# Autocorrelation mixing, causal latent attention, and a top-one mixture of experts

A Trainium2 kernel in raw Bass, and a series of changes to it. Each change is traced through the code, then its result is given.

The kernel mixes each of eight batches by autocorrelation delays, runs causal latent attention, and sends each token through one of four experts. `steps` drives a software pipeline over batches, in which one step does work for several batches and double buffers are picked by `par`. Pool scatters each batch's `rows` into `sorted_rows` at the row numbers in `pos`. `slots` then walks 19 tiles of sorted rows through a ring of `RING3` buffers, with hidden layers in `PS` banks 1 to 4, outputs in banks 5 and 6, and a scatter of `fin` to `out`. Counting semaphores order the engines and the transfers.

## The inputs

The reference program's inputs, by name, type and shape:

~~~text
x: float32 [8, 256, 128]
ctx_1024: float32 [8, 64, 128]
L0_xattn_Wq: float32 [128, 128]
L0_xattn_bq: float32 [128]
L0_xattn_Wk: float32 [128, 128]
L0_xattn_bk: float32 [128]
L0_xattn_Wv: float32 [128, 128]
L0_xattn_bv: float32 [128]
L0_xattn_Wo: float32 [128, 128]
L0_xattn_bo: float32 [128]
L0_ffn_norm1_w: float32 [128]
L0_ffn_norm2_w: float32 [128]
L0_ffn_Wq: float32 [128, 128]
L0_ffn_Wdkv: float32 [64, 128]
L0_ffn_Wuk: float32 [128, 64]
L0_ffn_Wuv: float32 [128, 64]
L0_ffn_Wo: float32 [128, 128]
L0_ffn_ln_g: float32 [64]
L0_ffn_ln_b: float32 [64]
L0_ffn_gate_w: float32 [4, 128]
L0_ffn_gate_b: float32 [4]
L0_ffn_W1: float32 [4, 512, 128]
L0_ffn_b1: float32 [4, 512]
L0_ffn_W2: float32 [4, 128, 512]
L0_ffn_b2: float32 [4, 128]
~~~

## The kernel

This version passes the check below. Parts that the changes do not touch are left out, as marked.

~~~python
from contextlib import ExitStack
import concourse.bass as bass
import numpy as np
from concourse import mybir
F32 = mybir.dt.float32
F16 = mybir.dt.float16
BF16 = mybir.dt.bfloat16
I32 = mybir.dt.int32
ALU = mybir.AluOpType
ACT = mybir.ActivationFunctionType
AX_X = mybir.AxisListType.X
P = 128
B, T, D = 8, 256, 128
S = 64
TT = T // P
NT = B * TT
PAIRS = B // 2
LN_EPS, RMS_EPS = 1e-5, 1e-6
TOPK = 11
WARM = 8
GAIN = 64.0
LOWEST = -3.0e38
WKT, WVT, WQB, WO, BKV, CTX, BO = 0, 128, 256, 385, 513, 515, 1027
PACK1 = BO + D
H, DH, L = 16, 8, 64
SCALE = float(DH) ** -0.5
SROWS = 4 * DH + 1
RING = 4
CHUNK = 2 * (T + P)
UNITS = H // 2
MAXU = 3 * H // 4
WQ, WQR, WDKV, WOF, N1, N2, ROPE = 0, 128, 256, 320, 448, 449, 450
WUK, WUKR, WUV, LNG, LNB = 962, 1090, 1218, 1346, 1347
PACK2 = 1348
E, HID = 4, 512
HK = HID // P
REGION = TT * B + 1
SLOTS = NT + E - 1
RING3 = 4
ROW = 2 * D + 1
NOWHERE = 2 * NT * P
# ... lines 42 to 45 left out
def build(nc, x, pack1, dft_x, dft_k, inv, pack2, pack3, pack4, sorted_rows, out):
    with ExitStack() as ctx:
        def sb(name, shape, dt=F32):
            return ctx.enter_context(nc.sbuf_tensor(name, shape, dt))
        def sem(name):
            return ctx.enter_context(nc.semaphore(name))
        PS = ctx.enter_context(nc.psum_tensor("PS", [P, 8, 512], F32))
        X = sb("X", [P, NT, D])
        XB = sb("XB", [P, NT, D])
        XN = sb("XN", [P, NT, D])
# ... lines 56 to 78 left out
        def tiles(a, par, g):
            return a[:].rearrange("p (g a c h) d -> p g c a (h d)", a=2, c=2, h=TT)[:, g, par]
# ... lines 81 to 111 left out
        EX = [PS[:, 2 * n:2 * n + 2, :].rearrange("p a b -> p (a b)") for n in range(2)]
        AV = PS[:, 6, :]
        def blocks(a, first):
            return bass.AP(a.tensor, a.offset + first, [list(a.ap[0]), [P * H // 2, 2 * TT], [P + DH, H // 2], [1, DH]])
        MISC = PS[:, 7, :]
        def tile_of(a, b, t=0, n=1):
            return a[:].rearrange("p n d -> p (n d)")[:, bass.ds(b * T + t * P, n * P)]
# ... lines 119 to 155 left out
        late, used = vst[:].rearrange("p a t h c -> p (a t h c)"), 0
        def view(*shape):
            nonlocal used
            n = int(np.prod(shape))
            used += n
            names = "abc"[:len(shape)]
            dims = {c: m for c, m in zip(names, shape)}
            return late[:, used - n:used].rearrange(f"p ({' '.join(names)}) -> p {' '.join(names)}", **dims)
        srt = view(RING3, ROW)
        hT3, res, fin = view(2, HK, P), view(2, D), view(2, D)
        where = sb("where", [P, 2], I32)
        w3_in, w3_ok, w4_in, w4_ok, blank_ok = (sem(n) for n in ("w3_in", "w3_ok", "w4_in", "w4_ok", "blank_ok"))
        ssq_ok, sqe_ok, rr_ok, xs_ok, rows_ok, logit_ok, choice, hit_ok, place_pe, place_ok, pos_ok, cum_ok = (
            sem(n) for n in ("ssq_ok", "sqe_ok", "rr_ok", "xs_ok", "rows_ok", "logit_ok", "choice", "hit_ok",
                             "place_pe", "place_ok", "pos_ok", "cum_ok"))
        sent, pad_in = [sem("sent0"), sem("sent1")], sem("pad_in")
        total_pe, table, slots_ok = sem("total_pe"), sem("table"), sem("slots_ok")
# ... lines 173 to 203 left out
        block = ctx.enter_context(nc.Block())
        def table_of(eng, table, first, n, most):
            return nc.values_load_multi_w_load_instructions(
                table[0:1, bass.ds(first, n)], engines=[eng.engine], min_val=0, max_val=most,
                skip_runtime_bounds_check_because="the table's entries are made from counts of tokens")[1]
        def hidden_tile(c):
            return w3[:, W1:W1 + E * HID].rearrange("p (e c k) -> p e c k", e=E, c=HK)[:, :, c]
        def by_expert(a):
            return a[:].rearrange("p (e k) -> p e k", e=E)
        def group(q, ahead):
            return RING3 + ahead if not isinstance(q, int) or q == 0 else SLOTS % RING3
        def later(s, n):
            return not isinstance(s, int) or s + n < SLOTS
        def has(b):
            return not isinstance(b, int) or 0 <= b < B
        def steps(eng, first, last):
            for i in range(first, 2):
                yield i, i % 2
            with eng.Fori(1, 3) as pair:
                yield 2 * pair, 0
                yield 2 * pair + 1, 1
            for i in range(6, last + 1):
                yield i, i % 2
        def slots(eng):
            for k in range(RING3):
                yield 0, k
            with eng.Fori(1, SLOTS // RING3) as q:
                for k in range(RING3):
                    yield q, k
            for k in range(SLOTS % RING3):
                yield SLOTS // RING3, k
        def early(i):
            return isinstance(i, int) and i < 0
        def wait(eng, s, value):
            if not isinstance(value, int) or value > 0:
                eng.wait_ge(s, value)
        def settle(eng, b):
            if not isinstance(b, int):
                eng.sem_inc(settled, 1)
        def stack(sp, b, par):
            wait(sp, sc_pe, UNITS * (b - 1))
            settle(sp, b)
            for n, done, dst in ((0, q_ok, qs), (1, k_ok, ks)):
                sp.wait_ge(done, b + 1)
                settle(sp, b)
                for c in range(4):
                    part = c // 2 if n == 0 else c % 2
                    sp.dma_start(dst[DH * c:DH * c + DH, par, :, :], parts[:, n, part, :]).then_inc(stack_in, 16)
        def m_row(sp, b, par, half):
            sp.wait_ge(m_neg, 2 * b + half + 1)
            settle(sp, b)
            wait(sp, sc_pe, UNITS * (b - 1))
            settle(sp, b)
            sp.dma_start(qs[4 * DH:SROWS, par, 8 * half:8 * half + 8, :], mneg[:, half, :]).then_inc(m_in[half], 16)
        def pad(eng, half):
            eng.wait_ge(slots_ok, 1)
            for at in table_of(eng, pad_at, half * E // 2, E // 2, (REGION * E - 1) * P):
                eng.dma_start(sorted_rows[bass.ds(at, P)], blank[:]).then_inc(pad_in, 16)
        @block.sync
        def _(sp):
# ... lines 264 to 300 left out
        def negate(act, b, half):
            act.wait_ge(m_pe, 2 * b + half + 1)
            wait(act, m_in[half], 16 * b)
            act.activation(mneg[:, half, :], MISC[0:H // 2, 0:T], ACT.Copy, scale=-1.0).then_inc(m_neg, 1)
        def high_half(act, b, n, total, high):
            act.wait_ge(total, b + 1)
            wait(act, stack_in, 128 * b)
            act.activation(parts[:, n, 0, :], qk[:], ACT.Copy).then_inc(high, 1)
        def scaled(act, b):
            act.wait_ge(nbias_ok, b + 1)
            wait(act, prep_pe, 6 * b - 5)
            settle(act, b)
            for t in range(TT):
                act.activation(hs[:, t, :], tile_of(X, b, t), ACT.Identity, bias=nbias[:, 1, t:t + 1],
                               scale=ars[:, 1, t:t + 1]).then_inc(hs_ok, 1)
# ... lines 316 to 335 left out
        def _(act):
# ... lines 337 to 359 left out
            for i, par in steps(act, -2, 9):
                for u in range(UNITS):
# ... lines 362 to 367 left out
                    if u == 0 and has(i - 2):
# ... lines 369 to 372 left out
                        for t in range(TT):
                            act.activation(rows[:, par, t, 0:D], tile_of(XN, b, t), ACT.Copy,
                                           scale=rr[:, t:t + 1]).then_inc(rows_ok, 1)
                    if u == 1 and has(i):
                        negate(act, i, 1)
# ... lines 378 to 397 left out
                    if u == (6 if has(i) else 1) and has(i - 1):
                        b = i - 1
                        act.wait_ge(x2_ok, b + 1)
                        wait(act, sqe_ok, b)
                        settle(act, b)
# ... lines 403 to 405 left out
            pad(act, 1)
            def high_features(s, par):
                act.wait_ge(yT_pe, s + 1)
                wait(act, hid_pe, 2 * s - 2)
                act.activation(yh[:, par, :], PS[:, 0, 0:P], ACT.Copy).then_inc(yh_ok, 1)
            def relus(s, par, at):
                act.wait_ge(hid_pe, 2 * s + 1)
                wait(act, out_pe, s - 1)
                settle(act, s)
                for c in range(HK // 2):
                    act.activation(hT3[:, par, c], PS[:, 1 + 2 * par, P * c:P * c + P], ACT.Relu,
                                   bias=w3[:, B1:B1 + E * HK][:, bass.ds(at, HK)][:, c:c + 1]).then_inc(relu_ok[0], 1)
            act.wait_ge(slots_ok, 4)
            columns = table_of(act, slot_h, 0, 1, HK * (E - 1))
            for s in range(3):
                high_features(s, s % 2)
            relus(0, 0, columns[0])
            for q, k in slots(act):
                s, par = RING3 * q + k, k % 2
                if k == 0:
                    columns = table_of(act, slot_h, RING3 * q, group(q, 1), HK * (E - 1))
                if later(s, 1):
                    relus(s + 1, 1 - par, columns[k + 1])
                if later(s, 3):
                    high_features(s + 3, 1 - par)
        def mask(pool, n, u):
            p = probs[:, u % RING, :]
            pool.wait_ge(exp_ok, n + 1)
            settle(pool, n)
            for blocks in (p[:, 0:2 * T].rearrange("p (h q) -> p h q", h=2)[:, :, 0:P],
                           p[:, 2 * T:CHUNK].rearrange("p (h q) -> p h q", h=2)):
                pool.affine_select(out=blocks, in_=blocks, compare_op=ALU.is_ge, fill=0.0, base=0,
                                   pattern=[[0, 2], [1, P]], channel_multiplier=-1).then_inc(mask_ok, 1)
        @block.gpsimd
        def _(pool):
# ... lines 441 to 456 left out
            for c in range(4):
                pool.wait_ge(stats_b, 4 * (c + 1))
                pool.tensor_scalar(rstd[:, 4 * c:4 * c + 4, 0:1], mv[:, 4 * c:4 * c + 4, 1:2], 1e-5, None,
                                   ALU.add).then_inc(var_eps, 1)
                pool.wait_ge(var_eps, c + 1)
                pool.tensor_tensor(rstd[:, 4 * c:4 * c + 4, 1:2], rstd[:, 4 * c:4 * c + 4, 0:1],
                                   half[:, 0:4].rearrange("p (a b) -> p a b", b=1), ALU.pow).then_inc(rstd_ok, 1)
            pool.wait_ge(w1_in, 16)
            for c in range(4):
                pool.wait_ge(x_in[c], 16)
                for t in range(4 * c, 4 * c + 4):
                    pool.tensor_tensor(XB[:, t, :], X[:, t, :], w1[:, BO:BO + D], ALU.add).then_inc(xb_ok, 1)
            pool.memset(tri[:], 1.0).then_inc(w4_ok, 1)
            pool.memset(onesb[:], 1.0).then_inc(w4_ok, 1)
# ... lines 471 to 477 left out
            pool.wait_ge(w3_in, 16)
            pool.tensor_copy(blank[:, 2 * D:ROW], w3[:, TOKEN + NT:TOKEN + NT + 1]).then_inc(blank_ok, 1)
            pool.tensor_scalar(w3[:, W1:W1 + E * HID], w3[:, W1:W1 + E * HID], w2[:, N2:N2 + 1], GAIN,
                               ALU.mult, ALU.mult).then_inc(w3_ok, 1)
            pool.tensor_scalar(w3[:, B1:B1 + E * HK], w3[:, B1:B1 + E * HK], GAIN, None, ALU.mult).then_inc(w3_ok, 1)
            pool.wait_ge(w4_in, 16)
            gate = w4[:, GATE:GATE + E * D].rearrange("p (e d) -> p e d", e=E)
            pool.tensor_tensor(gate, gate, w4[:, N2ROW:N2ROW + D].rearrange("p (e d) -> p e d", e=1).broadcast_to(
                [P, E, D]), ALU.mult).then_inc(w4_ok, 1)
            for c in range(HK):
                pool.wait_ge(w1_halves, HK + c)
                pool.tensor_tensor(by_expert(w1l[c]), hidden_tile(c), by_expert(w1h[c]), ALU.subtract).then_inc(
                    w1_halves, 1)
            for i, par in steps(pool, -2, 9):
                for u in range(UNITS):
                    if has(i):
                        mask(pool, UNITS * i + u, u)
                    if (u == 0 and has(i + 2) and not (early(i) and has(i + 1))) or (u == 3 and early(i) and not has(i + 1)):
# ... lines 496 to 499 left out
                        settle(pool, b)
                        pool.tensor_scalar(aeps[:, 0, :], amv[:, :, 1], LN_EPS, None, ALU.add).then_inc(a_eps, 1)
                        pool.tensor_scalar(aeps[:, 1, :], amv[:, :, 1], 1.0 + RMS_EPS, LN_EPS * RMS_EPS,
                                           ALU.mult, ALU.add).then_inc(a_eps, 1)
                        pool.wait_ge(a_eps, 2 * b + 2)
                        pool.tensor_tensor(ars[:], aeps[:], half[:, 0:2 * TT].rearrange("p (a b) -> p a b", b=TT),
                                           ALU.pow).then_inc(a_rstd, 1)
                    if u == 4 and has(i + 2):
# ... lines 508 to 510 left out
                        settle(pool, b)
                        pool.tensor_scalar(leps[:], lmv[:, :, 1], LN_EPS, None, ALU.add).then_inc(l_eps, 1)
                        pool.wait_ge(l_eps, b + 1)
                        pool.tensor_tensor(lrs[:], leps[:], half[:, 0:TT], ALU.pow).then_inc(l_rstd, 1)
                    if u == (7 if has(i) else 0) and has(i - 1):
                        b = i - 1
                        pool.wait_ge(ssq_ok, TT * b + TT)
                        wait(pool, rr_ok, b)
                        settle(pool, b)
                        pool.tensor_scalar(sqe[:], ssq[:], 1.0 / D, RMS_EPS, ALU.mult, ALU.add).then_inc(sqe_ok, 1)
                        pool.wait_ge(sqe_ok, b + 1)
                        wait(pool, rows_ok, TT * b)
                        settle(pool, b)
                        pool.tensor_tensor(rr[:], sqe[:], half[:, 0:TT], ALU.pow).then_inc(rr_ok, 1)
                    if u == (7 if has(i) else 0) and has(i - 1):
                        b, n = i - 1, 1 - par
                        pool.wait_ge(x2_ok, b + 1)
                        wait(pool, sent[n], 16 * (b - n))
                        settle(pool, b)
                        for t in range(TT):
                            pool.tensor_tensor(rows[:, n, t, D:2 * D], tile_of(X, b, t), tile_of(XN, b, t),
                                               ALU.add).then_inc(xs_ok, 1)
                        pool.tensor_copy(rows[:, n, :, 2 * D], w3[:, bass.ds(TT * b + TOKEN, TT)]).then_inc(xs_ok, 1)
                    if u == (6 if has(i) else 4) and has(i - 2):
                        b = i - 2
                        pool.wait_ge(pos_ok, b + 1)
                        pool.wait_ge(xs_ok, (TT + 1) * (b + 1))
                        settle(pool, b)
                        for t in range(TT):
                            pool.indirect_dma_start(sorted_rows, bass.IndirectOffsetOnAxis(ap=pos[:, par, t:t + 1], axis=0),
                                                    rows[:, par, t, :], None).then_inc(sent[par], 16)
            pool.wait_ge(slots_ok, 4)
            def residual(q, k):
                s, par = RING3 * q + k, k % 2
                at = pool.value_load(slot_b[0:1, bass.ds(s, 1)], min_val=0, max_val=D * (E - 1))
                pool.wait_ge(srt_in[k], 16 * (q + 1))
                wait(pool, fin_ok, s - 1)
                settle(pool, s)
                pool.tensor_tensor(res[:, par, :], srt[:, k, D:2 * D], w4[:, B2:B2 + E * D][:, bass.ds(at, D)],
                                   ALU.add).then_inc(res_ok, 1)
            residual(0, 0)
            for q, k in slots(pool):
                s, par = RING3 * q + k, k % 2
                if not isinstance(s, int) or s + 1 < SLOTS:
                    residual(q + (k + 1) // RING3, (k + 1) % RING3)
                pool.wait_ge(fin_ok, s + 1)
                settle(pool, s)
                pool.indirect_dma_start(out.rearrange("b t d -> (b t) d"),
                                        bass.IndirectOffsetOnAxis(ap=where[:, par:par + 1], axis=0), fin[:, par, :],
                                        None, bounds_check=NT * P - 1, oob_is_err=False).then_inc(put[par], 16)
        def scores(pe, b, par, u):
            n = UNITS * b + u
            if u == 0:
                pe.wait_ge(m_in[0], 16 * (b + 1))
            if u == 4:
                pe.wait_ge(m_in[1], 16 * (b + 1))
            wait(pe, exp_ok, n - 1)
            for j in range(2):
                pe.matmul(EX[u % 2][:, T * j:T * j + T], ks[:, par, 2 * u + j, 0:P],
                          qs[:, par, 2 * u + j, :], start=True, stop=True)
            for j in range(2):
                ins = pe.matmul(EX[u % 2][:, 2 * T + P * j:2 * T + P * j + P], ks[:, par, 2 * u + j, P:T],
                                qs[:, par, 2 * u + j, P:T], start=True, stop=True)
            ins.then_inc(sc_pe, 1)
        def weigh(pe, b, par, u):
            n = UNITS * b + u
# ... lines 577 to 580 left out
            for j in range(2):
# ... lines 582 to 585 left out
                ins = pe.matmul(out[:, P:T], vst[:, par, 1, h, :], probs[:, u % RING, 2 * T + P * j:2 * T + P * j + P],
                                start=False, stop=(h % 8 == 7), skip_group_check=True)
            ins.then_inc(av_pe, 1)
        def maxima(pe, b, par, v):
            n = MAXU * b + v
# ... lines 591 to 653 left out
        def values(pe, b):
            pe.wait_ge(k_tmp, b + 1)
            wait(pe, m_neg, 2 * b)
            for t in range(TT):
                ins = pe.matmul(MISC[:, P * t:P * t + P], latT[:, P * t:P * t + P], w2[0:L, WUV:WUV + P],
                                start=True, stop=True)
            ins.then_inc(prep_pe, 1)
# ... lines 661 to 696 left out
        def _(pe):
# ... lines 698 to 783 left out
            pe.matmul(MISC[:, 0:E], onesb[:], cum[:], start=True, stop=True).then_inc(total_pe, 1)
            def turn_rows(q, k):
                s = RING3 * q + k
                pe.wait_ge(srt_in[k], 16 * (q + 1))
                wait(pe, yl_ok, s)
                pe.transpose(PS[:, 0, 0:P], srt[:, k, 0:D], ident[:]).then_inc(yT_pe, 1)
            def hidden(s, par, c, at):
                o = PS[:, 1 + 2 * par + c // 2, P * (c % 2):P * (c % 2) + P]
                high, low = w1h[c][:, bass.ds(at, P)], w1l[c][:, bass.ds(at, P)]
                pe.matmul(o, high, yh[:, par, :], start=True, stop=False)
                pe.matmul(o, high, yl[:, par, :], start=False, stop=False)
                ins = pe.matmul(o, low, yh[:, par, :], start=False, stop=True)
                if c % 2:
                    ins.then_inc(hid_pe, 1)
            pe.wait_ge(slots_ok, 4)
            pe.wait_ge(w1_halves, 2 * HK)
            pe.wait_ge(second_in, 16 * HK)
            weights = table_of(pe, slot_b, 0, 2, D * (E - 1))
            for s in range(3):
                turn_rows(0, s)
            for s in range(2):
                pe.wait_ge(yl_ok, s + 1)
                for c in range(HK):
                    hidden(s, s, c, weights[s])
            for q, k in slots(pe):
                s, par = RING3 * q + k, k % 2
                if k == 0:
                    weights = table_of(pe, slot_b, RING3 * q, group(q, 2), D * (E - 1))
                pe.wait_ge(relu_ok[0], 2 * s + 2)
                pe.wait_ge(relu_ok[1], 2 * s + 2)
                wait(pe, fin_ok, s - 1)
                if later(s, 2):
                    pe.wait_ge(yl_ok, s + 3)
                if later(s, 3):
                    turn_rows(q + (k + 3) // RING3, (k + 3) % RING3)
                for c in range(HK):
                    ins = pe.matmul(PS[:, 5 + par, 0:D], hT3[:, par, c], second[c][:, bass.ds(weights[k], D)],
                                    start=(c == 0), stop=(c == HK - 1))
                    if c == HK - 1:
                        ins.then_inc(out_pe, 1)
                    if later(s, 2):
                        hidden(s + 2, par, c, weights[k + 2])
        def norm(dve, c):
            dve.wait_ge(rstd_ok, c + 1)
            for t in range(4 * c, 4 * c + 4):
                dve.tensor_scalar(XN[:, t, :], X[:, t, :], mv[:, t, 0:1], rstd[:, t, 1:2],
                                  ALU.subtract, ALU.mult).then_inc(xn_ok, 1)
        def rotate(dve, b, filled, tmp, total):
            dve.wait_ge(prep_pe, filled)
            dve.tensor_tensor(rope[:], MISC, w2[:, ROPE:ROPE + 512], ALU.mult).then_inc(tmp, 1)
            dve.wait_ge(tmp, b + 1)
            dve.tensor_tensor(qk[:], rope[:, 0:T], rope[:, T:2 * T], ALU.add).then_inc(total, 1)
            dve.wait_ge(total, b + 1)
        def low_half(dve, b, n, high, done):
            wait(dve, stack_in, 128 * b)
            dve.wait_ge(high, b + 1)
            dve.tensor_tensor(parts[:, n, 1, :], qk[:], parts[:, n, 0, :], ALU.subtract).then_inc(done, 1)
        def prep_dve(dve, b, u):
            if u == 0:
                for t in range(TT):
                    dve.bn_stats(ast[:, t, :], tile_of(X, b, t)).then_inc(a_stats, 1)
                for t in range(TT):
                    dve.wait_ge(a_stats, TT * b + t + 1)
                    settle(dve, b)
                    dve.bn_aggr(amv[:, t, :], ast[:, t, :]).then_inc(a_aggr, 1)
            if u == 1:
                dve.wait_ge(a_rstd, b + 1)
                wait(dve, hs_ok, TT * b)
                wait(dve, xn1_ok, TT * b)
                dve.scalar_tensor_tensor(out=nbias[:], in0=amv[:, :, 0:1].rearrange("p t a -> p a t").broadcast_to(
                    [P, 2, TT]), scalar=-1.0, in1=ars[:], op0=ALU.mult, op1=ALU.mult).then_inc(nbias_ok, 1)
            if u == 4:
                dve.wait_ge(lat_sb, b + 1)
                for t in range(TT):
                    dve.bn_stats(lst[:, t, :], lat[:, t, :]).then_inc(l_stats, 1)
                for t in range(TT):
                    dve.wait_ge(l_stats, TT * b + t + 1)
                    settle(dve, b)
                    dve.bn_aggr(lmv[:, t, :], lst[:, t, :]).then_inc(l_aggr, 1)
            if u == 4:
                rotate(dve, b, 6 * b + 3, q_tmp, q_sum)
            if u == 5:
                dve.wait_ge(l_rstd, b + 1)
                for t in range(TT):
                    dve.tensor_scalar(latn[:, t, :], lat[:, t, :], lmv[:, t, 0:1], lrs[:, t:t + 1],
                                      ALU.subtract, ALU.mult).then_inc(latn_ok, 1)
            if u == 7:
                rotate(dve, b, 6 * b + 5, k_tmp, k_sum)
        def normalize(dve, b, parts_of):
            for c in parts_of:
                dve.wait_ge(av_sb, b + 1)
                dve.reciprocal(rec[:, P * c:P * c + P], avs[P // 2:P, P * c:P * c + P]).then_inc(rec_ok, 1)
            for c in parts_of:
                dve.wait_ge(rec_ok, 4 * b + c + 1)
                wait(dve, fin_pe, b)
                n, at = c // 2, P * (c % 2)
                dve.tensor_tensor(attnT[64 * n:64 * n + 64, at:at + P], avs[0:P // 2, P * c:P * c + P],
                                  rec[:, P * c:P * c + P], ALU.mult).then_inc(attn_ok, 1)
        def row_max(dve, b, par, v):
            dve.wait_ge(max_pe, MAXU * b + v + 1)
            bank = PS[:, 4 + v % 2, :]
            g, r = v // 3, v % 3
            if r < 2:
                dve.tensor_reduce(mx[:, par, 1, 4 * g + 2 * r:4 * g + 2 * r + 2],
                                  bank.rearrange("p (h k) -> p h k", h=2), AX_X, ALU.max).then_inc(max_ok, 1)
            else:
                dve.tensor_reduce(mx[:, par, 0, 4 * g:4 * g + 4],
                                  bank.rearrange("p (h k) -> p h k", h=4), AX_X, ALU.max).then_inc(max_ok, 1)
        def score(dve, b, par):
            dve.wait_ge(rows_ok, TT * b + TT)
            for t in range(TT):
                for e in range(E):
                    dve.scalar_tensor_tensor(out=dot[:, t, e], in0=rows[:, par, t, 0:D], scalar=1.0,
                                             in1=w4[:, GATE + D * e:GATE + D * e + D], op0=ALU.mult, op1=ALU.mult,
                                             accum_out=logit[:, t, e:e + 1]).then_inc(logit_ok, 1)
        def choose(dve, b):
            row = lambda at: w4[:, at:at + E].rearrange("p (t e) -> p t e", t=1).broadcast_to([P, TT, E])
            dve.wait_ge(logit_ok, TT * E * (b + 1))
            dve.tensor_tensor(logit[:], logit[:], row(GB), ALU.add).then_inc(choice, 1)
            dve.wait_ge(choice, 5 * b + 1)
            dve.tensor_reduce(lead[:], logit[:], AX_X, ALU.max).then_inc(choice, 1)
            dve.wait_ge(choice, 5 * b + 2)
            dve.tensor_tensor(tied[:], logit[:], lead[:].broadcast_to([P, TT, E]), ALU.is_equal).then_inc(choice, 1)
            dve.wait_ge(choice, 5 * b + 3)
            dve.tensor_tensor(tied[:], tied[:], row(RANK), ALU.mult).then_inc(choice, 1)
            dve.wait_ge(choice, 5 * b + 4)
            dve.tensor_reduce(lead[:], tied[:], AX_X, ALU.max).then_inc(choice, 1)
            dve.wait_ge(choice, 5 * b + 5)
            wait(dve, cum_ok, TT * b)
            dve.tensor_tensor(hit[:], row(RANK), lead[:].broadcast_to([P, TT, E]), ALU.is_equal).then_inc(hit_ok, 1)
        def rank(dve, b, par):
            dve.wait_ge(place_pe, b + 1)
            dve.tensor_tensor(place[:], MISC[:, 0:TT * E].rearrange("p (t e) -> p t e", t=TT), hit[:],
                              ALU.mult).then_inc(place_ok, 1)
            dve.wait_ge(hit_ok, b + 1)
            for t in range(TT):
                wait(dve, cum_ok, TT * b + t)
                dve.tensor_tensor(cum[:], cum[:], hit[:, t, :], ALU.add).then_inc(cum_ok, 1)
            dve.wait_ge(place_ok, b + 1)
            with nc.allow_low_precision(reason="row numbers are whole"):
                dve.tensor_reduce(pos[:, par, :].rearrange("p (t e) -> p t e", e=1), place[:], AX_X,
                                  ALU.add).then_inc(pos_ok, 1)
        @block.vector
        def _(dve):
            for c in range(4):
                dve.wait_ge(x_in[c], 16)
# ... lines 930 to 934 left out
                if c == 0:
                    dve.wait_ge(w1_in, 16)
                    for n in range(2):
                        dve.tensor_copy(bkv[:, n, :], w1[:, BKV + n:BKV + n + 1].broadcast_to([P, P])).then_inc(
                            bias_rows, 1)
                    dve.wait_ge(fold_pe, 1)
                    dve.tensor_copy(mn[:], PS[:, 4, 0:257]).then_inc(fold_sb, 1)
                if c == 1:
# ... lines 943 to 946 left out
                    for n in range(PAIRS):
                        dve.wait_ge(kqv_pe, n + 1)
                        dve.tensor_tensor(kqv[:, n, :], PS[:, n, 0:257], biasbc[:], ALU.add).then_inc(kqv_sb, 1)
                if c > 1:
                    norm(dve, c - 1)
# ... lines 952 to 957 left out
            for n in range(4):
                dve.wait_ge(xdft_pe, n + 1)
                dve.wait_ge(kdft_sb, n + 1)
                dve.tensor_tensor(prod[:, n, :], PS[:, n, :], kd[:, n, :], ALU.mult).then_inc(prod_ok, 1)
                dve.wait_ge(prod_ok, n + 1)
                dve.tensor_reduce(cross[:, n % 2, :, n // 2:n // 2 + 1], prod[:, n, :].rearrange("p (a b) -> p a b", b=P),
                                  AX_X, ALU.add).then_inc(cross_ok, 1)
            dve.wait_ge(w2_in, 16)
            dve.tensor_scalar(w2[:, WQ:WDKV + L], w2[:, WQ:WDKV + L], w2[:, N1:N1 + 1], None,
                              ALU.mult).then_inc(w2_ok, 1)
            dve.wait_ge(ids, 3)
            dve.tensor_copy(identb[:], ident[:]).then_inc(w2_ok, 1)
# ... lines 970 to 974 left out
            dve.wait_ge(topk, 3)
            dve.tensor_scalar(tot[:, 0:1], top[:, 0:1], -1.0, None, ALU.mult).then_inc(topk, 1)
            dve.match_replace(work[:, 0, :], top[:, 0:8], mean[:], LOWEST).then_inc(topk, 1)
            dve.wait_ge(topk, 5)
# ... lines 979 to 985 left out
            dve.scalar_tensor_tensor(out=work[:, 0, :], in0=work[:, 0, :], scalar=0.99 * LOWEST, in1=work[:, 1, :],
                                     op0=ALU.is_le, op1=ALU.mult, accum_out=tot[:, 1:2]).then_inc(topk, 1)
            dve.wait_ge(topk, 9)
            dve.reciprocal(tot[:, 2:3], tot[:, 1:2]).then_inc(topk, 1)
            dve.wait_ge(topk, 10)
            dve.tensor_scalar(soft[:].rearrange("p (a b) -> p a b", a=2), work[:, 0:1, :].broadcast_to([B, 2, T]),
                              tot[:, 2:3], None, ALU.mult).then_inc(soft_ok, 1)
            dve.wait_ge(xb_ok, NT)
            for n in range(4):
                par, g = n % 2, n // 2
                dve.wait_ge(x1_pe, 4 * g + 3 + par)
                dve.tensor_tensor(tiles(X, par, g), PS[:, 2 * par + g, :].rearrange("p (a d) -> p a d", d=T),
                                  tiles(XB, par, g), ALU.add).then_inc(x1_ok, 1)
                if n == 0:
                    dve.wait_ge(x1_ok, 1)
# ... lines 1001 to 1005 left out
            for i, par in steps(dve, -2, 9):
                for u in range(UNITS):
                    if u == (5 if has(i) else 1) and has(i - 1):
# ... lines 1009 to 1011 left out
                        dve.tensor_tensor(tile_of(XN, b, 0, TT), MISC[:, 0:T], tile_of(XN, b, 0, TT),
                                          ALU.add).then_inc(x2_ok, 1)
                    if has(i + 2) and u == 0 and not early(i):
                        prep_dve(dve, i + 2, 0)
                    if has(i - 1) and not has(i) and u == 0:
                        normalize(dve, i - 1, range(4))
                    if u == 0 and has(i - 2):
                        score(dve, i - 2, par)
                    if u == (0 if has(i) else 2) and has(i - 2):
                        choose(dve, i - 2)
                    if has(i + 2) and u == 1 and not early(i):
                        prep_dve(dve, i + 2, 1)
                    if u == 3 and has(i + 3) and not has(i + 1):
                        prep_dve(dve, i + 3, 0)
                    if has(i - 1) and has(i) and 1 <= u <= 4:
# ... lines 1027 to 1048 left out
            dve.wait_ge(table, 1)
            dve.tensor_reduce(flat_of(count[:]), full[:], AX_X, ALU.add).then_inc(table, 1)
            dve.wait_ge(table, 2)
            dve.tensor_scalar(shift[:], count[:], -1.0, float(REGION), ALU.mult, ALU.add).then_inc(table, 1)
            dve.tensor_copy(ends[:, 0:1], count[:, 0:1]).then_inc(table, 1)
            for e in range(1, E):
                dve.wait_ge(table, 3 + e)
                dve.tensor_tensor(ends[:, e:e + 1], ends[:, e - 1:e], count[:, e:e + 1], ALU.add).then_inc(table, 1)
            dve.wait_ge(table, 3 + E)
            slot = w4[0:1, SLOT:SLOT + SLOTS]
# ... lines 1059 to 1061 left out
            dve.wait_ge(table, 4 + E)
            dve.tensor_tensor(skip[:], beyond[:], across(shift[:]), ALU.mult).then_inc(table, 1)
            dve.tensor_reduce(chosen[:].rearrange("p (n e) -> p n e", e=1), beyond[:, :, 0:E - 1], AX_X,
                              ALU.add).then_inc(table, 1)
            dve.wait_ge(table, 5 + E)
            dve.tensor_reduce(base[:].rearrange("p (n e) -> p n e", e=1), skip[:], AX_X, ALU.add).then_inc(table, 1)
            dve.wait_ge(table, 6 + E)
            dve.tensor_scalar(slot_b[:], chosen[:], float(D), None, ALU.mult).then_inc(slots_ok, 1)
            dve.tensor_scalar(slot_h[:], chosen[:], float(HK), None, ALU.mult).then_inc(slots_ok, 1)
            dve.wait_ge(table, 7 + E)
            dve.scalar_tensor_tensor(out=slot_row[:], in0=base[:], scalar=float(P), in1=w4[0:1, SLOTP:SLOTP + SLOTS],
                                     op0=ALU.mult, op1=ALU.add).then_inc(slots_ok, 1)
            def low_features(s, par):
                dve.wait_ge(yh_ok, s + 1)
                wait(dve, hid_pe, 2 * s - 2)
                dve.tensor_tensor(yl[:, par, :], PS[:, 0, 0:P], yh[:, par, :], ALU.subtract).then_inc(yl_ok, 1)
            def relus(s, par, at):
                dve.wait_ge(hid_pe, 2 * s + 2)
                wait(dve, out_pe, s - 1)
                for c in range(HK // 2, HK):
                    dve.tensor_scalar(hT3[:, par, c], PS[:, 2 + 2 * par, P * (c % 2):P * (c % 2) + P],
                                      w3[:, B1:B1 + E * HK][:, bass.ds(at, HK)][:, c:c + 1], 0.0, ALU.add,
                                      ALU.max).then_inc(relu_ok[1], 1)
            dve.wait_ge(slots_ok, 4)
            columns = table_of(dve, slot_h, 0, 1, HK * (E - 1))
            for s in range(3):
                low_features(s, s % 2)
            relus(0, 0, columns[0])
            for q, k in slots(dve):
                s, par = RING3 * q + k, k % 2
                if k == 0:
                    columns = table_of(dve, slot_h, RING3 * q, group(q, 1), HK * (E - 1))
                if later(s, 1):
                    relus(s + 1, 1 - par, columns[k + 1])
                if later(s, 3):
                    low_features(s + 3, 1 - par)
                dve.wait_ge(srt_in[k], 16 * (q + 1))
                wait(dve, put[par], 32 * q + 16 * (k // 2))
                dve.tensor_copy(where[:, par:par + 1], srt[:, k, 2 * D:ROW]).then_inc(where_ok, 1)
                dve.wait_ge(out_pe, s + 1)
                dve.wait_ge(res_ok, s + 1)
                dve.scalar_tensor_tensor(out=fin[:, par, :], in0=PS[:, 5 + par, 0:D], scalar=1.0 / GAIN,
                                         in1=res[:, par, :], op0=ALU.mult, op1=ALU.add).then_inc(fin_ok, 1)
def fourier():
    t, f = np.arange(T), np.arange(T // 2)
    w = 2 * np.pi / T
    forth = np.concatenate([np.cos(w * np.outer(t, f)), np.cos(np.pi * t)[:, None],
                            -np.sin(w * np.outer(t, f[1:]))], 1)
    delay = (-t) % T
    back = np.concatenate([2 * np.cos(w * np.outer(f, delay)), np.cos(np.pi * delay)[None],
                           2 * np.sin(w * np.outer(f[1:], delay))], 0)
    back[0] = 1
    back /= T * D
    tiles = lambda a: np.ascontiguousarray(a.reshape(TT, P, T).transpose(1, 0, 2).astype(np.float32))
    short = forth[S - 1::-1]
    return tiles(forth), np.concatenate([short, short]).astype(np.float32), tiles(back)
def rotation():
    half = DH // 2
    freq = (1.0 / 10000.0 ** (np.arange(half, dtype=np.float32) / np.float32(half))).astype(np.float32)
    ang = (np.arange(T, dtype=np.float32)[:, None] * freq[None]).astype(np.float32)
    cos, sin = np.cos(ang), np.sin(ang)
    return (np.repeat(np.concatenate([cos, cos], 1).T, H, 0), np.repeat(np.concatenate([-sin, sin], 1).T, H, 0))
def kernel(**inputs):
# ... lines 1125 to 1153 left out
    aps = {k: nc.dram_tensor(k, v.shape, mybir.dt.from_np(v.dtype), kind="ExternalInput").ap()
           for k, v in arrays.items()}
    out = nc.dram_tensor("out", (B, T, D), F32, kind="ExternalOutput").ap()
    sorted_rows = nc.dram_tensor("sorted_rows", ((REGION * E + E - 1) * P, ROW), F32, kind="Internal").ap()
# ... lines 1158 to 1161 left out
~~~

## The check

Each version is built for the chip and then run in the instruction-level simulator with its race detector on. The run must end, and the outputs must be finite and agree with the reference within bounds. A version can fail by a data race (a PSUM bank conflict among them), a semaphore race, a deadlock, NaN or inf, wrong values, a read of memory that it has not written, or a refusal by the build. The simulator fills memory that was never written with NaN and refuses most reads of bytes that still belong to an earlier tile.

## Change 1, to the kernel above

~~~diff
--- before.py
+++ after.py
@@ -162,8 +162,8 @@
             dims = {c: m for c, m in zip(names, shape)}
             return late[:, used - n:used].rearrange(f"p ({' '.join(names)}) -> p {' '.join(names)}", **dims)
         srt = view(RING3, ROW)
-        hT3, res, fin = view(2, HK, P), view(2, D), view(2, D)
-        where = sb("where", [P, 2], I32)
+        hT3, res, fin = view(2, HK, P), view(RING3, D), view(RING3, D)
+        where = sb("where", [P, RING3], I32)
         w3_in, w3_ok, w4_in, w4_ok, blank_ok = (sem(n) for n in ("w3_in", "w3_ok", "w4_in", "w4_ok", "blank_ok"))
         ssq_ok, sqe_ok, rr_ok, xs_ok, rows_ok, logit_ok, choice, hit_ok, place_pe, place_ok, pos_ok, cum_ok = (
             sem(n) for n in ("ssq_ok", "sqe_ok", "rr_ok", "xs_ok", "rows_ok", "logit_ok", "choice", "hit_ok",
@@ -541,22 +541,23 @@
                                                     rows[:, par, t, :], None).then_inc(sent[par], 16)
             pool.wait_ge(slots_ok, 4)
             def residual(q, k):
-                s, par = RING3 * q + k, k % 2
+                s = RING3 * q + k
                 at = pool.value_load(slot_b[0:1, bass.ds(s, 1)], min_val=0, max_val=D * (E - 1))
                 pool.wait_ge(srt_in[k], 16 * (q + 1))
-                wait(pool, fin_ok, s - 1)
+                wait(pool, fin_ok, s - RING3 + 1)
                 settle(pool, s)
-                pool.tensor_tensor(res[:, par, :], srt[:, k, D:2 * D], w4[:, B2:B2 + E * D][:, bass.ds(at, D)],
+                pool.tensor_tensor(res[:, k, :], srt[:, k, D:2 * D], w4[:, B2:B2 + E * D][:, bass.ds(at, D)],
                                    ALU.add).then_inc(res_ok, 1)
             residual(0, 0)
+            residual(0, 1)
             for q, k in slots(pool):
                 s, par = RING3 * q + k, k % 2
-                if not isinstance(s, int) or s + 1 < SLOTS:
-                    residual(q + (k + 1) // RING3, (k + 1) % RING3)
+                if later(s, 2):
+                    residual(q + (k + 2) // RING3, (k + 2) % RING3)
                 pool.wait_ge(fin_ok, s + 1)
                 settle(pool, s)
                 pool.indirect_dma_start(out.rearrange("b t d -> (b t) d"),
-                                        bass.IndirectOffsetOnAxis(ap=where[:, par:par + 1], axis=0), fin[:, par, :],
+                                        bass.IndirectOffsetOnAxis(ap=where[:, k:k + 1], axis=0), fin[:, k, :],
                                         None, bounds_check=NT * P - 1, oob_is_err=False).then_inc(put[par], 16)
         def scores(pe, b, par, u):
             n = UNITS * b + u
@@ -1084,8 +1085,14 @@
                                       ALU.max).then_inc(relu_ok[1], 1)
             dve.wait_ge(slots_ok, 4)
             columns = table_of(dve, slot_h, 0, 1, HK * (E - 1))
+            def numbers(q, k):
+                dve.wait_ge(srt_in[k], 16 * (q + 1))
+                wait(dve, put[k % 2], 32 * q - 16 + 16 * (k // 2) if not isinstance(q, int) or q else 0)
+                dve.tensor_copy(where[:, k:k + 1], srt[:, k, 2 * D:ROW]).then_inc(where_ok, 1)
             for s in range(3):
                 low_features(s, s % 2)
+            numbers(0, 0)
+            numbers(0, 1)
             relus(0, 0, columns[0])
             for q, k in slots(dve):
                 s, par = RING3 * q + k, k % 2
@@ -1095,13 +1102,12 @@
                     relus(s + 1, 1 - par, columns[k + 1])
                 if later(s, 3):
                     low_features(s + 3, 1 - par)
-                dve.wait_ge(srt_in[k], 16 * (q + 1))
-                wait(dve, put[par], 32 * q + 16 * (k // 2))
-                dve.tensor_copy(where[:, par:par + 1], srt[:, k, 2 * D:ROW]).then_inc(where_ok, 1)
+                if later(s, 2):
+                    numbers(q + (k + 2) // RING3, (k + 2) % RING3)
                 dve.wait_ge(out_pe, s + 1)
                 dve.wait_ge(res_ok, s + 1)
-                dve.scalar_tensor_tensor(out=fin[:, par, :], in0=PS[:, 5 + par, 0:D], scalar=1.0 / GAIN,
-                                         in1=res[:, par, :], op0=ALU.mult, op1=ALU.add).then_inc(fin_ok, 1)
+                dve.scalar_tensor_tensor(out=fin[:, k, :], in0=PS[:, 5 + par, 0:D], scalar=1.0 / GAIN,
+                                         in1=res[:, k, :], op0=ALU.mult, op1=ALU.add).then_inc(fin_ok, 1)
 def fourier():
     t, f = np.arange(T), np.arange(T // 2)
     w = 2 * np.pi / T
~~~

The change gives `res`, `fin` and `where` one buffer per `RING3` slot instead of two, and runs `residual` and the copy into `where`, now in `numbers`, two slots ahead. Two things are to be checked: whether the `put` count in `numbers` covers the scatter that last read `where[:, k]` and `fin[:, k]`, and whether `residual`'s `fin_ok` count covers the last reader of `res[:, k]`.

Slot `s` is `RING3 * q + k`, and the scatter that last read `where[:, k]` and `fin[:, k]` belongs to slot `s - 4`. Before it, `2 * (q - 1) + k // 2` scatters of its parity added 16 each, so its own 16 bring `put[k % 2]` to `32 * q - 16 + 16 * (k // 2)`. That is the value `numbers` waits for. `numbers` for slot `s` runs in DVE iteration `s - 2`, ahead of the `fin_ok` increment to `s - 1` that the scatter of slot `s - 2` needs, so no later transfer can fill the count early. The write of `fin[:, k]` comes two iterations later on DVE. Tail slots 16 to 18 had their `numbers` in iterations 14 to 16.

`res[:, k]` is last read by the `scalar_tensor_tensor` of slot `s - 4`, which takes `fin_ok` to `s - 3`. The wait value `s - RING3 + 1` is the same number. Pool calls `residual` for slot `s + 2` in iteration `s`, having already passed `fin_ok` at `s`, so the required `s - 1` never blocks. Both reuses are ordered.

Verdict: it passes the check.

Result: the version passed the check.

## Change 2, on top of change 1

~~~diff
--- before.py
+++ after.py
@@ -520,6 +520,7 @@
                         pool.tensor_scalar(sqe[:], ssq[:], 1.0 / D, RMS_EPS, ALU.mult, ALU.add).then_inc(sqe_ok, 1)
                         pool.wait_ge(sqe_ok, b + 1)
                         wait(pool, rows_ok, TT * b)
+                        wait(pool, choice, 6 * b)
                         settle(pool, b)
                         pool.tensor_tensor(rr[:], sqe[:], half[:, 0:TT], ALU.pow).then_inc(rr_ok, 1)
                     if u == (7 if has(i) else 0) and has(i - 1):
@@ -535,6 +536,7 @@
                         b = i - 2
                         pool.wait_ge(pos_ok, b + 1)
                         pool.wait_ge(xs_ok, (TT + 1) * (b + 1))
+                        pool.wait_ge(rows_ok, TT * (b + 1))
                         settle(pool, b)
                         for t in range(TT):
                             pool.indirect_dma_start(sorted_rows, bass.IndirectOffsetOnAxis(ap=pos[:, par, t:t + 1], axis=0),
@@ -891,25 +893,31 @@
                 dve.tensor_reduce(mx[:, par, 0, 4 * g:4 * g + 4],
                                   bank.rearrange("p (h k) -> p h k", h=4), AX_X, ALU.max).then_inc(max_ok, 1)
         def score(dve, b, par):
-            dve.wait_ge(rows_ok, TT * b + TT)
+            dve.wait_ge(x2_ok, b + 1)
+            wait(dve, choice, 6 * b)
+            settle(dve, b)
             for t in range(TT):
                 for e in range(E):
-                    dve.scalar_tensor_tensor(out=dot[:, t, e], in0=rows[:, par, t, 0:D], scalar=1.0,
+                    dve.scalar_tensor_tensor(out=dot[:, t, e], in0=tile_of(XN, b, t), scalar=1.0,
                                              in1=w4[:, GATE + D * e:GATE + D * e + D], op0=ALU.mult, op1=ALU.mult,
                                              accum_out=logit[:, t, e:e + 1]).then_inc(logit_ok, 1)
         def choose(dve, b):
             row = lambda at: w4[:, at:at + E].rearrange("p (t e) -> p t e", t=1).broadcast_to([P, TT, E])
             dve.wait_ge(logit_ok, TT * E * (b + 1))
+            dve.wait_ge(rr_ok, b + 1)
+            dve.tensor_tensor(logit[:], logit[:], rr[:].rearrange("p (t e) -> p t e", e=1).broadcast_to([P, TT, E]),
+                              ALU.mult).then_inc(choice, 1)
+            dve.wait_ge(choice, 6 * b + 1)
             dve.tensor_tensor(logit[:], logit[:], row(GB), ALU.add).then_inc(choice, 1)
-            dve.wait_ge(choice, 5 * b + 1)
+            dve.wait_ge(choice, 6 * b + 2)
             dve.tensor_reduce(lead[:], logit[:], AX_X, ALU.max).then_inc(choice, 1)
-            dve.wait_ge(choice, 5 * b + 2)
+            dve.wait_ge(choice, 6 * b + 3)
             dve.tensor_tensor(tied[:], logit[:], lead[:].broadcast_to([P, TT, E]), ALU.is_equal).then_inc(choice, 1)
-            dve.wait_ge(choice, 5 * b + 3)
+            dve.wait_ge(choice, 6 * b + 4)
             dve.tensor_tensor(tied[:], tied[:], row(RANK), ALU.mult).then_inc(choice, 1)
-            dve.wait_ge(choice, 5 * b + 4)
+            dve.wait_ge(choice, 6 * b + 5)
             dve.tensor_reduce(lead[:], tied[:], AX_X, ALU.max).then_inc(choice, 1)
-            dve.wait_ge(choice, 5 * b + 5)
+            dve.wait_ge(choice, 6 * b + 6)
             wait(dve, cum_ok, TT * b)
             dve.tensor_tensor(hit[:], row(RANK), lead[:].broadcast_to([P, TT, E]), ALU.is_equal).then_inc(hit_ok, 1)
         def rank(dve, b, par):
@@ -921,6 +929,7 @@
                 wait(dve, cum_ok, TT * b + t)
                 dve.tensor_tensor(cum[:], cum[:], hit[:, t, :], ALU.add).then_inc(cum_ok, 1)
             dve.wait_ge(place_ok, b + 1)
+            wait(dve, sent[par], 16 * (b - par))
             with nc.allow_low_precision(reason="row numbers are whole"):
                 dve.tensor_reduce(pos[:, par, :].rearrange("p (t e) -> p t e", e=1), place[:], AX_X,
                                   ALU.add).then_inc(pos_ok, 1)
@@ -1016,9 +1025,11 @@
                         prep_dve(dve, i + 2, 0)
                     if has(i - 1) and not has(i) and u == 0:
                         normalize(dve, i - 1, range(4))
+                    if u == 0 and has(i - 2) and has(i - 1):
+                        score(dve, i - 2, par)
+                    if u == 1 and has(i - 1) and not has(i):
+                        score(dve, i - 1, 1 - par)
                     if u == 0 and has(i - 2):
-                        score(dve, i - 2, par)
-                    if u == (0 if has(i) else 2) and has(i - 2):
                         choose(dve, i - 2)
                     if has(i + 2) and u == 1 and not early(i):
                         prep_dve(dve, i + 2, 1)
~~~

The change makes `score` read `XN` instead of `rows`, applies `rr` to `logit` inside `choose`, and scores the last batch a step earlier. Two things are to be checked: whether the `choice` counts, now six per batch, protect `logit` and `rr` until their last reads, and whether `rows_ok` and `sent` order the scatter's use of `rows` and `pos` without `score`'s old wait.

`choose` increments `choice` six times: the `rr` product, the `GB` sum, the maximum, the `is_equal` test, the `RANK` product and the second maximum. The last read of `logit` is the fourth, and the only read of `rr` in `choose` is the first. `score` waits for `6 * b` before rewriting `logit`, and Pool waits for `choice` at `6 * b` and `rows_ok` at `TT * b` before rewriting `rr`, which ACT also reads, so the reads of both for batch `b - 1` are over. At the end, Pool's `rr` for batch 7 in step 8 needs 42, which `choose` of batch 6 supplies at `u == 0`, itself waiting on Pool only for `rr_ok` at 7, from step 7.

ACT writes columns `0:D` of `rows` with two `rows_ok` increments per batch, and the scatter now waits for `TT * (b + 1)` beside `xs_ok`. `sent[par]` gains 32 per batch of its parity, so the batches before `b` total `16 * (b - par)`, the value `rank` waits for. The scatter of `b` needs `pos_ok` at `b + 1`, made after that wait, so it cannot fill the count. `score` reads `XN` behind `x2_ok`.

Verdict: it passes the check.

Result: the version passed the check.

## Change 3, on top of change 1

~~~diff
--- before.py
+++ after.py
@@ -162,7 +162,7 @@
             dims = {c: m for c, m in zip(names, shape)}
             return late[:, used - n:used].rearrange(f"p ({' '.join(names)}) -> p {' '.join(names)}", **dims)
         srt = view(RING3, ROW)
-        hT3, res, fin = view(2, HK, P), view(RING3, D), view(RING3, D)
+        hT3, res, fin = view(2, HK, P), view(RING3, D), view(2, D)
         where = sb("where", [P, RING3], I32)
         w3_in, w3_ok, w4_in, w4_ok, blank_ok = (sem(n) for n in ("w3_in", "w3_ok", "w4_in", "w4_ok", "blank_ok"))
         ssq_ok, sqe_ok, rr_ok, xs_ok, rows_ok, logit_ok, choice, hit_ok, place_pe, place_ok, pos_ok, cum_ok = (
@@ -557,7 +557,7 @@
                 pool.wait_ge(fin_ok, s + 1)
                 settle(pool, s)
                 pool.indirect_dma_start(out.rearrange("b t d -> (b t) d"),
-                                        bass.IndirectOffsetOnAxis(ap=where[:, k:k + 1], axis=0), fin[:, k, :],
+                                        bass.IndirectOffsetOnAxis(ap=where[:, k:k + 1], axis=0), fin[:, par, :],
                                         None, bounds_check=NT * P - 1, oob_is_err=False).then_inc(put[par], 16)
         def scores(pe, b, par, u):
             n = UNITS * b + u
@@ -1106,7 +1106,7 @@
                     numbers(q + (k + 2) // RING3, (k + 2) % RING3)
                 dve.wait_ge(out_pe, s + 1)
                 dve.wait_ge(res_ok, s + 1)
-                dve.scalar_tensor_tensor(out=fin[:, k, :], in0=PS[:, 5 + par, 0:D], scalar=1.0 / GAIN,
+                dve.scalar_tensor_tensor(out=fin[:, par, :], in0=PS[:, 5 + par, 0:D], scalar=1.0 / GAIN,
                                          in1=res[:, k, :], op0=ALU.mult, op1=ALU.add).then_inc(fin_ok, 1)
 def fourier():
     t, f = np.arange(T), np.arange(T // 2)
~~~

The change reduces `fin` from `RING3` buffers to two, indexed by `par`, while `res` and `where` keep `RING3`. Two things are to be checked: whether the `put` wait in `numbers` for slot `s + 2` covers the scatter that last read `fin[:, par, :]` before slot `s` writes it, and whether the same order holds in the slots where `later(s, 2)` is false.

In iteration `s` DVE calls `numbers` for slot `s + 2` before it writes `fin[:, par, :]`. That call waits for the scatter of slot `s + 2 - 4`, which is `s - 2`, on `put[par]`. Slot `s - 2` has the same parity and is the last reader of this `fin` buffer, so wherever the call is made the write follows the scatter's full count.

`SLOTS` is 19, so `later(s, 2)` is false for slots 17 and 18. Slot 17 has `q` 4 and `k` 1 and writes `fin[:, 1, :]`, last read by the scatter of slot 15, the eighth on `put[1]`, complete at 128. The last wait DVE made on `put[1]` was `numbers(4, 1)` in iteration 15: `32 * 4 - 16`, or 112, which covers the odd slots 1 to 13.

The waits left in iteration 17 are on `hid_pe`, `out_pe` and `res_ok`. `res_ok` at 18 comes from `residual` of slot 17, which Pool issues before the scatter of slot 15. None of them follows that scatter's completion, so DVE may overwrite `fin[:, 1, :]` while it is still being read. Slot 18 has the same gap against slot 16, but slot 17 comes first.

Verdict: it fails with a data race.

Result: the version failed with a data race.

~~~text
RaceCondition: Single-core race (core 0)
WRITE(vst) without proper synchronization with prior op READ(vst) that updates put1 to 128, but this WRITE only waited on put1 >= 112. The prior op is SDMA packets on SWDGE queue 0 (qPoolDynamic) engines 0,1,2,3,4,5,6,7,8,9,10,11,12,13,14,15 (#31 on engine 0).
Prior Instruction I-2184 :  PL DMACopy out=[dt.float32@out_set:[[128, 2048], [1, 128]]] in=[dt.float32@vst_set+2692:[[8192, 128], [1, 128]], dt.int32@where_set+3:[[4, 128], [1, 1]], R[Pool_val_2047_2182]] queue=qPoolDynamic mode=Copy oob_is_err=False cce_op=AluOpType.bypass single_packet=False ant_dge_precooked=False  update:S[put1]+=16
[cut]
~~~

## Change 4, to the kernel above

~~~diff
--- before.py
+++ after.py
@@ -210,10 +210,8 @@
             return w3[:, W1:W1 + E * HID].rearrange("p (e c k) -> p e c k", e=E, c=HK)[:, :, c]
         def by_expert(a):
             return a[:].rearrange("p (e k) -> p e k", e=E)
-        def group(q, ahead):
-            return RING3 + ahead if not isinstance(q, int) or q == 0 else SLOTS % RING3
-        def later(s, n):
-            return not isinstance(s, int) or s + n < SLOTS
+        def group(q, most):
+            return (RING3 + 1 if not isinstance(q, int) or q == 0 else SLOTS % RING3), most
         def has(b):
             return not isinstance(b, int) or 0 <= b < B
         def steps(eng, first, last):
@@ -417,17 +415,17 @@
                                    bias=w3[:, B1:B1 + E * HK][:, bass.ds(at, HK)][:, c:c + 1]).then_inc(relu_ok[0], 1)
             act.wait_ge(slots_ok, 4)
             columns = table_of(act, slot_h, 0, 1, HK * (E - 1))
-            for s in range(3):
-                high_features(s, s % 2)
+            high_features(0, 0)
+            high_features(1, 1)
             relus(0, 0, columns[0])
             for q, k in slots(act):
                 s, par = RING3 * q + k, k % 2
                 if k == 0:
-                    columns = table_of(act, slot_h, RING3 * q, group(q, 1), HK * (E - 1))
-                if later(s, 1):
+                    columns = table_of(act, slot_h, RING3 * q, *group(q, HK * (E - 1)))
+                if not isinstance(s, int) or s + 2 < SLOTS:
+                    high_features(s + 2, par)
+                if not isinstance(s, int) or s + 1 < SLOTS:
                     relus(s + 1, 1 - par, columns[k + 1])
-                if later(s, 3):
-                    high_features(s + 3, 1 - par)
         def mask(pool, n, u):
             p = probs[:, u % RING, :]
             pool.wait_ge(exp_ok, n + 1)
@@ -787,42 +785,40 @@
                 pe.wait_ge(srt_in[k], 16 * (q + 1))
                 wait(pe, yl_ok, s)
                 pe.transpose(PS[:, 0, 0:P], srt[:, k, 0:D], ident[:]).then_inc(yT_pe, 1)
-            def hidden(s, par, c, at):
-                o = PS[:, 1 + 2 * par + c // 2, P * (c % 2):P * (c % 2) + P]
-                high, low = w1h[c][:, bass.ds(at, P)], w1l[c][:, bass.ds(at, P)]
-                pe.matmul(o, high, yh[:, par, :], start=True, stop=False)
-                pe.matmul(o, high, yl[:, par, :], start=False, stop=False)
-                ins = pe.matmul(o, low, yh[:, par, :], start=False, stop=True)
-                if c % 2:
-                    ins.then_inc(hid_pe, 1)
+            def hidden(s, par, at):
+                pe.wait_ge(yl_ok, s + 1)
+                for c in range(HK):
+                    if c % 2 == 0:
+                        wait(pe, relu_ok[c // 2], 2 * s - 2)
+                    o = PS[:, 1 + 2 * par + c // 2, P * (c % 2):P * (c % 2) + P]
+                    high, low = w1h[c][:, bass.ds(at, P)], w1l[c][:, bass.ds(at, P)]
+                    pe.matmul(o, high, yh[:, par, :], start=True, stop=False)
+                    pe.matmul(o, high, yl[:, par, :], start=False, stop=False)
+                    ins = pe.matmul(o, low, yh[:, par, :], start=False, stop=True)
+                    if c % 2:
+                        ins.then_inc(hid_pe, 1)
             pe.wait_ge(slots_ok, 4)
             pe.wait_ge(w1_halves, 2 * HK)
             pe.wait_ge(second_in, 16 * HK)
-            weights = table_of(pe, slot_b, 0, 2, D * (E - 1))
-            for s in range(3):
-                turn_rows(0, s)
-            for s in range(2):
-                pe.wait_ge(yl_ok, s + 1)
-                for c in range(HK):
-                    hidden(s, s, c, weights[s])
+            turn_rows(0, 0)
+            turn_rows(0, 1)
+            weights = table_of(pe, slot_b, 0, 1, D * (E - 1))
+            hidden(0, 0, weights[0])
             for q, k in slots(pe):
                 s, par = RING3 * q + k, k % 2
                 if k == 0:
-                    weights = table_of(pe, slot_b, RING3 * q, group(q, 2), D * (E - 1))
+                    weights = table_of(pe, slot_b, RING3 * q, *group(q, D * (E - 1)))
+                if not isinstance(s, int) or s + 2 < SLOTS:
+                    turn_rows(q + (k + 2) // RING3, (k + 2) % RING3)
+                if not isinstance(s, int) or s + 1 < SLOTS:
+                    hidden(s + 1, 1 - par, weights[k + 1])
                 pe.wait_ge(relu_ok[0], 2 * s + 2)
                 pe.wait_ge(relu_ok[1], 2 * s + 2)
                 wait(pe, fin_ok, s - 1)
-                if later(s, 2):
-                    pe.wait_ge(yl_ok, s + 3)
-                if later(s, 3):
-                    turn_rows(q + (k + 3) // RING3, (k + 3) % RING3)
                 for c in range(HK):
                     ins = pe.matmul(PS[:, 5 + par, 0:D], hT3[:, par, c], second[c][:, bass.ds(weights[k], D)],
                                     start=(c == 0), stop=(c == HK - 1))
-                    if c == HK - 1:
-                        ins.then_inc(out_pe, 1)
-                    if later(s, 2):
-                        hidden(s + 2, par, c, weights[k + 2])
+                ins.then_inc(out_pe, 1)
         def norm(dve, c):
             dve.wait_ge(rstd_ok, c + 1)
             for t in range(4 * c, 4 * c + 4):
@@ -1084,17 +1080,17 @@
                                       ALU.max).then_inc(relu_ok[1], 1)
             dve.wait_ge(slots_ok, 4)
             columns = table_of(dve, slot_h, 0, 1, HK * (E - 1))
-            for s in range(3):
-                low_features(s, s % 2)
+            low_features(0, 0)
+            low_features(1, 1)
             relus(0, 0, columns[0])
             for q, k in slots(dve):
                 s, par = RING3 * q + k, k % 2
                 if k == 0:
-                    columns = table_of(dve, slot_h, RING3 * q, group(q, 1), HK * (E - 1))
-                if later(s, 1):
+                    columns = table_of(dve, slot_h, RING3 * q, *group(q, HK * (E - 1)))
+                if not isinstance(s, int) or s + 2 < SLOTS:
+                    low_features(s + 2, par)
+                if not isinstance(s, int) or s + 1 < SLOTS:
                     relus(s + 1, 1 - par, columns[k + 1])
-                if later(s, 3):
-                    low_features(s + 3, 1 - par)
                 dve.wait_ge(srt_in[k], 16 * (q + 1))
                 wait(dve, put[par], 32 * q + 16 * (k // 2))
                 dve.tensor_copy(where[:, par:par + 1], srt[:, k, 2 * D:ROW]).then_inc(where_ok, 1)
~~~

The change shortens the expert pipeline's lookahead by one slot and issues `hidden` for the next slot whole, before the current slot's output matmuls. Two things are to be checked: whether the `relu_ok`, `hid_pe` and `yl_ok` counts cover every reuse of the `PS` banks, `yh` and `yl`, and whether the new order of `turn_rows`, `high_features`, `low_features`, `hidden` and `relus` leaves no cycle of waits.

`relus` adds two to each `relu_ok` per slot, `hidden` two to `hid_pe`, and `low_features` one to `yl_ok`. `hidden` of slot `s` refills the banks of slot `s - 2`, whose readers bring `relu_ok` to `2 * s - 2`, awaited at `c` 0 for ACT's bank and `c` 2 for DVE's. `yh` and `yl` are rewritten after `hid_pe` reaches `2 * s - 2`, the end of `hidden` for `s - 2`. `turn_rows` refills bank 0 after `yl_ok` reaches `s`, when `low_features` of `s - 1`, and the `yh` copy it waits for, are done. Output banks keep `fin_ok` at `s - 1`.

In iteration `s` the chain runs `turn_rows(s + 2)`, `high_features(s + 2)`, `low_features(s + 2)`. Its `hid_pe` wait is `2 * s + 2`, met by `hidden(s)` one iteration earlier. `hidden(s + 1)` needs `yl_ok` at `s + 2` and `relu_ok` at `2 * s`, both from earlier iterations. `relus(s + 1)` needs that `hidden` and `out_pe` at `s`, and the output of `s` needs `relus(s)` from iteration `s - 1`. Each wait points to an earlier iteration or to an earlier link of the same chain, so no circle closes.

Verdict: it passes the check.

Result: the version passed the check.
